# A change to a kernel

A Trainium2 kernel in raw Bass. Each change is traced through the code before it is run; then its result is given, and at the end why.

## The inputs

From the reference program:

~~~python
kernel_name = 'mk_lm_tower_d4_tok_ids768_r4_a88902'
~~~

The reference program's inputs, by name, type and shape:

~~~text
x: int32 [16, 128]
L0_tok_token_emb_table: float32 [119547, 192]
L0_tok_token_type_emb_table: float32 [2, 192]
L0_tok_full_position_emb_table: float32 [128, 192]
L0_attn_Wq: float32 [192, 192]
L0_attn_bq: float32 [192]
L0_attn_Wk: float32 [192, 192]
L0_attn_bk: float32 [192]
L0_attn_Wv: float32 [192, 192]
L0_attn_bv: float32 [192]
L0_ffn_router_w: float32 [16, 192]
L0_ffn_w1: float32 [192, 3072]
L0_ffn_w2: float32 [3072, 192]
L1_attn_norm_w: float32 [192]
L1_attn_norm_b: float32 [192]
L1_attn_in_w: float32 [768, 192]
L1_attn_conv_w: float32 [384, 4]
L1_attn_conv_b: float32 [384]
L1_attn_xproj_w: float32 [44, 384]
L1_attn_dt_w: float32 [384, 12]
L1_attn_dt_b: float32 [384]
L1_attn_A_log: float32 [384, 16]
L1_attn_D: float32 [384]
L1_attn_out_w: float32 [192, 384]
L1_ffn_Wr: float32 [8, 192]
L1_ffn_W1: float32 [8, 768, 192]
L1_ffn_b1: float32 [8, 768]
L1_ffn_W2: float32 [8, 192, 768]
L1_ffn_b2: float32 [8, 192]
L1_ffn_sW1: float32 [768, 192]
L1_ffn_sb1: float32 [768]
L1_ffn_sW2: float32 [192, 768]
L1_ffn_sb2: float32 [192]
L2_attn_w_qkv: float32 [576, 192]
L2_attn_b_qkv: float32 [576]
L2_attn_w_proj: float32 [192, 192]
L2_attn_b_proj: float32 [192]
L2_ffn_P: float32 [8, 192, 16]
L2_ffn_C: float32 [8, 64, 16]
L2_ffn_W1: float32 [8, 64, 16, 32]
L2_ffn_b1: float32 [8, 64, 32]
L2_ffn_W2: float32 [8, 64, 32, 16]
L2_ffn_b2: float32 [8, 64, 16]
L2_ffn_G1: float32 [128, 64]
L2_ffn_g1b: float32 [64]
L2_ffn_G2: float32 [64, 192]
L2_ffn_g2b: float32 [192]
L3_attn_w_qkv: float32 [192, 2304]
L3_attn_scale: float32 [12]
L3_attn_w_out: float32 [768, 192]
L3_attn_b_out: float32 [192]
L3_ffn_switch_w: float32 [192, 8]
L3_ffn_switch_b: float32 [8]
L3_ffn_w1: float32 [8, 192, 768]
L3_ffn_b1: float32 [8, 768]
L3_ffn_w2: float32 [8, 768, 192]
L3_ffn_b2: float32 [8, 192]
~~~

## The kernel

This version passes the check below. Parts that the changes do not touch are left out, as marked.

~~~python
from contextlib import ExitStack
import concourse.bass as bass
from concourse import mybir
F32 = mybir.dt.float32
BF16 = mybir.dt.bfloat16
I32 = mybir.dt.int32
I16 = mybir.dt.int16
BF16_ONE = 0x3F80
ALU = mybir.AluOpType
ACT = mybir.ActivationFunctionType
AX = mybir.AxisListType
P = 128
NB = 16
D = 192
DC = 96
NG = 4
GS = NB // NG
GT = GS * P
T = NB * P
# ... lines 20 to 25 left out
        self.eng, self.sem, self.base, self.n = eng, sem, 0, 0
    def round(self, i, per_round, before=0):
# ... lines 28 to 30 left out
    def end_round(self, before=0):
# ... lines 32 to 35 left out
    def step(self, ins):
        self.n += 1
        ins.then_inc(self.sem, 1)
        self.eng.wait_ge(self.sem, self.base + self.n)
# ... lines 40 to 50 left out
    def sb(self, name, shape, dt=F32):
        return self.ctx.enter_context(self.nc.sbuf_tensor(f"{self.name}_{name}", shape, dt))
    def psum(self, name, shape, dt=F32):
        return self.ctx.enter_context(self.nc.psum_tensor(f"{self.name}_{name}", shape, dt))
    def sem(self, name):
        self.sems.append(self.nc.alloc_semaphore(f"{self.name}_{name}"))
        return self.sems[-1]
# ... lines 58 to 61 left out
def embed_stage(nc, m, a):
    with Stage(nc, "emb") as s:
# ... lines 64 to 71 left out
        ids_in, consts_in, rows_in = s.sem("ids_in"), s.sem("consts_in"), s.sem("rows_in")
# ... lines 73 to 84 left out
        def _(pool):
            pool.wait_ge(ids_in, 16)
            for b in range(NB):
                nc.gpsimd.indirect_dma_start(
                    m.h[:, b, :], None, a["table"],
                    bass.IndirectOffsetOnAxis(ap=ids[:, b:b + 1], axis=0)).then_inc(rows_in, 16)
# ... lines 91 to 96 left out
        def _(v):
# ... lines 98 to 104 left out
            v.wait_ge(rows_in, 16 * NB)
# ... lines 106 to 130 left out
def norm_stage(nc, m, a, name, src=None, router=None, n_routes=0, affine=None, want_xn=False, add_src=False):
    src = m.h if src is None else src
    with Stage(nc, name) as s:
        sq = s.sb("sq", [P, NB, D])
        tot, runs = s.sb("tot", [P, NB]), s.sb("runs", [P, NB, D // 16])
# ... lines 136 to 139 left out
        rows = [s.sb(f"rows{i}", [P, GS, D]) for i in range(2)]
        cols = [s.sb(f"cols{i}", [DC, 2, GT]) for i in range(2)]
        turned = [s.psum(f"turned{i}", [P, 2, 512]) for i in range(2)]
# ... lines 143 to 228 left out
        def _(act):
            act.wait_ge(var_ready, 1)
            nc.scalar.activation(std[:], var[:], ACT.Sqrt).then_inc(std_ready, 1)
            with act.Fori(0, NG // 2) as i:
                for k in range(2):
# ... lines 234 to 237 left out
                    nc.scalar.activation(cols[k][:], turned[k][0:DC], ACT.Copy).then_inc(cols_ready[k], 1)
# ... lines 239 to 247 left out
        def _(pool):
            with pool.Fori(0, NG // 2) as i:
                for k in range(2):
                    g = 2 * i + k
                    if want_xn:
                        pool.wait_ge(rows_ready[k], i + 1)
                        nc.gpsimd.tensor_copy(m.xn[:, bass.ds(g * GS, GS), :], rows[k][:]).then_inc(rows_kept[k], 1)
                    pool.wait_ge(cols_ready[k], i + 1)
                    nc.gpsimd.tensor_copy(m.xt[:, :, bass.ds(g * GT, GT)], cols[k][:]).then_inc(cols_kept[k], 1)
# ... lines 257 to 312 left out
def experts_stage(nc, m, a, name, tiles, func, w1, w2):
    E, NT = len(tiles), sum(tiles)
    NUP = 3
    assert NT % NUP == 0
    with Stage(nc, name) as s:
# ... lines 318 to 329 stand in the diff
        @block.sync
# ... lines 331 to 344 stand in the diff
        @block.tensor
        def _(pe):
            pe.wait_ge(w_in, 32)
            with pe.Fori(0, NG) as g:
                pe.wait_ge(xg_ready, g + 1)
                def up_products(e):
                    for f in range(sum(tiles[:e]), sum(tiles[:e + 1])):
                        pe.wait_ge(h_ready, g * NT + f + 1)
# ... lines 353 to 355 left out
                        last.then_inc(up_ready, 1)
                def down_products(e):
                    f0 = sum(tiles[:e])
                    pe.wait_ge(h_ready, NUP + g * NT + f0 + tiles[e])
# ... lines 360 to 364 left out
                    last.then_inc(dn_ready, 1)
# ... lines 366 to 371 left out
        def _(act):
            act.wait_ge(w_in, 32)
            act.sem_inc(h_ready, NUP)
            with act.Fori(0, NG) as g:
                for e in range(E):
                    act.wait_ge(dn_ready, g * E + max(e - 1, 0))
                    for f in range(tiles[e]):
                        k = sum(tiles[:e]) + f
                        act.wait_ge(up_ready, g * NT + k + 1)
                        nc.scalar.activation(ht[e % 2][:, f, :], up[k % NUP][:], func).then_inc(h_ready, 1)
        @block.vector
        def _(v):
            with v.Fori(0, NG) as g:
                for e in range(E):
                    v.wait_ge(dn_ready, g * E + e + 1)
                    v.wait_ge(dn_added, g * E + e)
                    for t in range(GS):
                        at = m.h[:, bass.ds(g * GS + t, 1), :].rearrange("p a d -> p (a d)")
                        gate = m.gate[:, bass.ds(g * GS + t, 1), e:e + 1].rearrange("p a d -> p (a d)")
                        last = nc.vector.scalar_tensor_tensor(at, dn[e % 2][:, t, 0:D], gate, at, ALU.mult, ALU.add)
                    last.then_inc(dn_added, 1)
E3, F3 = 8, 6
# ... lines 394 to 401 stand in the diff
        w2 = s.sb("w2", [P, E3, W2_COLS])
        sw1 = s.sb("sw1", [DC, 2, F3, P])
        sw2 = s.sb("sw2", [P, F3, D])
        sb1 = s.sb("sb1", [P, F3])
        sb2 = s.sb("sb2", [1, D])
        shared = s.sb("shared", [P, 2, 2, F3, P])
        w1c = [shared[0:KX, i] for i in range(2)]
        w2c = [s.sb(f"w2c{i}", [P, F3 + 1, D]) for i in range(2)]
# ... lines 410 to 415 stand in the diff
        picked_bf = s.sb("picked_bf", [P, E3, NB], BF16)
        upto = s.sb("upto", [P, E3, NB])
        ahead = s.sb("ahead", [P, E3, NB], BF16)
# ... lines 419 to 422 left out
        place = [s.sb(f"place{k}", [P, NB]) for k in range(2)]
        place_i = [s.sb(f"place_i{k}", [P, NB], I32) for k in range(2)]
        share = [s.sb(f"share{k}", [P, NB]) for k in range(2)]
# ... lines 426 to 432 stand in the diff
               s.sb("sht", [P, F3, GT])]
        o = [s.sb(f"o{i}", [P, D]) for i in range(ORING)]
        up = [s.psum(f"up{i}", [P, 512]) for i in range(4)]
# ... lines 436 to 481 stand in the diff
            pool.wait_ge(s_dn, GS)
            for i in range(NT3):
                e = pool.value_load(expert_i[0:1, i:i + 1], min_val=0, max_val=E3 - 1)
                if i >= 1:
                    pool.wait_ge(w2_ready, i)
                if i >= 2:
                    pool.wait_ge(up_ready, 2 * (i - 1))
                nc.gpsimd.tensor_copy(w1c[i % 2].rearrange("k c f p -> k (c f p)"),
                                      w1[:, bass.ds(e, 1), :].rearrange("k a c -> k (a c)")).then_inc(w1_ready, 1)
                pool.wait_ge(w1_ready, i + 1)
# ... lines 492 to 507 stand in the diff
                for f in range(F3):
                    j = g * F3 + f
                    if j >= 4:
                        pe.wait_ge(s_h, j - 3)
# ... lines 512 to 514 left out
                    last.then_inc(s_up, 1)
            def shared_down(g):
                pe.wait_ge(s_h, F3 * (g + 1))
                for t in range(GS):
                    j = g * GS + t
                    if j >= 2:
                        pe.wait_ge(s_added, j - 1)
# ... lines 522 to 525 left out
                    last.then_inc(s_dn, 1)
            def turn(i):
                pe.wait_ge(rows_in[i % XRING], 16 * (i // XRING + 1))
# ... lines 529 to 532 left out
                last.then_inc(turned, 1)
            def up_products(i):
                pe.wait_ge(kept_x, i + 1)
                pe.wait_ge(w1_ready, i + 1)
                if i >= 2:
                    pe.wait_ge(h_ready, 2 * (i - 1))
                for f in range(F3):
# ... lines 540 to 543 left out
                    if f in (3, F3 - 1):
                        last.then_inc(up_ready, 1)
            def down_products(i):
                pe.wait_ge(h_ready, 2 * (i + 1))
                pe.wait_ge(w2_ready, i + 1)
                if i >= 2:
                    pe.wait_ge(o_ready, i - 1)
# ... lines 551 to 553 left out
                last.then_inc(dn_ready, 1)
            pe.wait_ge(split, 1)
# ... lines 556 to 565 left out
            pe.wait_ge(s_added, GS * EARLY)
# ... lines 567 to 574 left out
            pe.wait_ge(h_ready, 2 * NT3)
            pe.wait_ge(o_ready, NT3)
# ... lines 577 to 582 left out
        def _(act):
            def keep_shared(g):
                if g >= 2:
                    act.wait_ge(s_dn, GS * (g - 1))
                for f in range(F3):
                    j = g * F3 + f
                    act.wait_ge(s_up, j + 1)
                    nc.scalar.activation(sht[g % 2][:, f, :], up[j % 4][:], ACT.Relu, bias=sb1[:, f:f + 1])\
                        .then_inc(s_h, 1)
# ... lines 592 to 594 left out
            for i in range(NT3):
                if i >= 2:
                    act.wait_ge(dn_ready, i - 1)
                for half, (f0, f1) in enumerate(((0, 4), (4, F3))):
                    act.wait_ge(up_ready, 2 * i + half + 1)
                    nc.scalar.activation(ht[i % 2][:, f0:f1, :].rearrange("p f t -> p (f t)"),
                                         up[i % 2 * 2 + half][:, 0:(f1 - f0) * P], ACT.Relu).then_inc(h_ready, 1)
            for g in range(EARLY, NG):
                keep_shared(g)
        @block.vector
        def _(v):
            c = Chain(v, dve)
            chosen, gate = m.chosen[:], m.gate[:, :, 0:E3]
# ... lines 608 to 617 stand in the diff
            v.sem_inc(split, 1)
            v.wait_ge(counted, 1)
            c.step(nc.vector.tensor_tensor(upto[:], along(marks[:], 1, by_expert),
# ... lines 621 to 627 left out
            for k in range(2):
                c.step(nc.vector.scalar_tensor_tensor(mine[:], chosen, float(k), slot[:].rearrange("p e t -> p t e"),
                                                      ALU.is_equal, ALU.mult))
                c.step(nc.vector.tensor_reduce(place[k][:], mine[:], AX.X, ALU.add))
                c.step(nc.vector.tensor_copy(place_i[k][:], place[k][:]))
                v.sem_inc(placed, 1)
            ids = [1, NT3, E3]
            c.step(nc.vector.tensor_tensor(past[:], along(tiles[:], 2, ids), along(ends[0:1, :], 1, ids), ALU.is_ge))
            c.step(nc.vector.tensor_reduce(expert[:], past[:], AX.X, ALU.add))
            c.step(nc.vector.tensor_scalar(expert_i[:], expert[:], float(E3 - 1), None, ALU.min))
            v.sem_inc(tiles_known, 1)
# ... lines 639 to 644 stand in the diff
                    v.wait_ge(s_dn, j + 1)
                    nc.vector.scalar_tensor_tensor(m.h[:, j, :], dn[j % 2][:, 0:D], 0.2, m.h[:, j, :],
                                                   ALU.mult, ALU.add).then_inc(s_added, 1)
            def keep_x(i):
                v.wait_ge(turned, i + 1)
                if i >= 2:
                    v.wait_ge(up_ready, 2 * (i - 1))
                nc.vector.tensor_copy(xs[i % 2][0:DC], tr[:, 0:2 * P].rearrange("k (c t) -> k c t", c=2))\
                    .then_inc(kept_x, 1)
            def keep_o(i):
                v.wait_ge(dn_ready, i + 1)
                if i >= ORING:
                    v.wait_ge(stored[i % ORING], 16 * (i // ORING))
                nc.vector.tensor_tensor(o[i % ORING][:], dn[i % 2][:, 0:D], w2c[i % 2][:, F3, :], ALU.add)\
                    .then_inc(o_ready, 1)
            v.wait_ge(cleared, 2)
            for g in range(EARLY):
                add_shared(g)
            keep_x(0)
            for i in range(NT3):
                if i + 1 < NT3:
                    keep_x(i + 1)
                if i:
                    keep_o(i - 1)
            keep_o(NT3 - 1)
# ... lines 670 to 678 stand in the diff
def retention_stage(nc, m, a, scratch):
    with Stage(nc, "ret") as s:
        wq = s.sb("wq", [DC, 2, HG * P])
        wk = s.sb("wk", [DC, 2, HG * P])
# ... lines 683 to 698 left out
        back = s.sb("back", [P, NB, D])
# ... lines 700 to 704 left out
        o_ready, rs_ready, mean_ready = s.sem("o_ready"), s.sem("rs_ready"), s.sem("mean_ready")
        rsq_ready, var_ready, eps_added = s.sem("rsq_ready"), s.sem("var_ready"), s.sem("eps_added")
        std_ready, normed, stored = s.sem("std_ready"), s.sem("normed"), s.sem("stored")
# ... lines 708 to 710 left out
        def _(sp):
# ... lines 712 to 714 left out
            with sp.Fori(0, NB) as b:
                sp.wait_ge(normed, b + 1)
                sp.dma_start(scratch[bass.ds(b, 1)].rearrange("b h s d -> s (b h) d"), o[:]).then_inc(stored, 16)
            sp.wait_ge(stored, 16 * NB)
# ... lines 719 to 721 left out
        def _(pool):
            with pool.Fori(0, NB) as b:
                pool.wait_ge(proj_ready, b)
                nc.gpsimd.tensor_copy(xs[:], m.xt[:, :, bass.ds(b * P, P)]).then_inc(xs_ready, 1)
        @block.tensor
        def _(pe):
# ... lines 728 to 749 left out
            def outputs(b, par):
# ... lines 751 to 757 left out
                last.then_inc(o_ready, 1)
# ... lines 759 to 782 left out
        def _(v):
# ... lines 784 to 791 left out
            def sequence(b, par, more=True):
# ... lines 793 to 802 left out
                v.wait_ge(o_ready, b + 1)
                v.wait_ge(stored, 16 * b)
# ... lines 805 to 825 left out
            v.wait_ge(back_in, 16)
            nc.vector.tensor_tensor(m.h[:], m.h[:], back[:], ALU.add)
CAP = int(1.25 * T / 8)
SLOT_P, SLOT_T = 108, 3
# ... lines 830 to 838 stand in the diff
        w2 = s.sb("w2", [P, E7 * F7, D])
        b1 = s.sb("b1", [P, E7 * F7])
        b2 = s.sb("b2", [P, E7, D])
        base = s.sb("base", [P, E7])
# ... lines 843 to 845 left out
        p_row = s.sb("p_row", [P, T])
        route = s.sb("route", [P, NB, E7], BF16)
        above = [s.sb(f"above{i}", [P, T], BF16) for i in range(N_ABOVE)]
        level = [s.sb(f"level{i}", [P, P], BF16) for i in range(2)]
        count = s.sb("count", [P, NB, E7])
# ... lines 851 to 855 left out
        slot_in, slot_out = s.sb("slot_in", [P, NB], I32), s.sb("slot_out", [P, NB], I32)
        zero = s.sb("zero", [SLOT_P, NB * E7])
        rows = [s.sb(f"rows{i}", [SLOT_P, SLOT_T, D]) for i in range(3)]
        xs = [s.sb(f"xs{i}", [DC, 2, SLOTS]) for i in range(2)]
        ht = [s.sb(f"ht{i}", [P, F7, SLOTS]) for i in range(2)]
        o = [s.sb(f"o{i}", [SLOT_P, SLOT_T, D]) for i in range(2)]
        y = s.sb("y", [P, NB, D])
        up = [s.psum(f"up{i}", [P, 512]) for i in range(2)]
# ... lines 864 to 870 stand in the diff
             "turned copied key_out key_in consts_in zeroed w_in compared counted placed scattered "
             "turned_x kept_x up_ready h_ready dn_ready o_ready dve").split())
        rows_in = [s.sem(f"rows_in{i}") for i in range(3)]
        stored = [s.sem(f"stored{i}") for i in range(2)]
# ... lines 875 to 877 left out
        def _(sp):
# ... lines 879 to 889 left out
            sp.dma_start(w2[:], a["L3_w2"]).then_inc(w_in, 16)
            sp.wait_ge(scattered, 16 * NB)
            for e in range(E7 + 2):
                if e < E7:
                    if e >= 3:
                        sp.wait_ge(turned_x, e - 2)
                    sp.dma_start(rows[e % 3][:].rearrange("p t d -> p (t d)"), x_rows[e]).then_inc(rows_in[e % 3], 16)
                if e >= 2:
                    sp.wait_ge(o_ready, e - 1)
                    sp.dma_start(o_rows[e - 2], o[e % 2][:].rearrange("p t d -> p (t d)"))\
                        .then_inc(stored[e % 2], 16)
        @block.gpsimd
        def _(pool):
# ... lines 903 to 909 stand in the diff
                pool.wait_ge(stored[i], 16 * E7 // 2)
            for b in range(NB):
                nc.gpsimd.indirect_dma_start(y[:, b, :], None, m.out_scratch,
                                             bass.IndirectOffsetOnAxis(ap=slot_out[:, b:b + 1], axis=0))\
                    .then_inc(y_in[b], 16)
        @block.tensor
        def _(pe):
            nc.tensor.transpose(col_ps[0:NB, 0:P], m.prob_max[:], m.ident[:]).then_inc(turned, 1)
            pe.wait_ge(zeroed, 1)
            nc.tensor.matmul(cnt_ps[:, 0:NB * E7], m.ones[0:SLOT_P, :], zero[:], start=True, stop=False)
            for j in range(NB):
                pe.wait_ge(compared, j + 1)
                for t in range(NB):
                    last = nc.tensor.matmul(cnt_ps[:, t * E7:(t + 1) * E7], above[j % N_ABOVE][:, t * P:(t + 1) * P],
# ... lines 924 to 926 left out
            def turn(e):
                pe.wait_ge(rows_in[e % 3], 16 * (e // 3 + 1))
# ... lines 929 to 935 left out
            def up_products(e):
                pe.wait_ge(kept_x, e + 1)
                for f in range(F7):
                    k = e * F7 + f
                    if k >= 2:
                        pe.wait_ge(h_ready, k - 1)
# ... lines 942 to 944 left out
                    last.then_inc(up_ready, 1)
            def down_products(e):
                pe.wait_ge(h_ready, F7 * (e + 1))
                if e >= 2:
                    pe.wait_ge(o_ready, e - 1)
# ... lines 950 to 954 left out
                last.then_inc(dn_ready, 1)
# ... lines 956 to 966 left out
        def _(act):
            act.wait_ge(turned, 1)
            nc.scalar.activation(p_col[:], col_ps[0:NB, 0:P], ACT.Copy).then_inc(copied, 1)
            act.wait_ge(w_in, 64)
            for e in range(E7):
                if e >= 2:
                    act.wait_ge(dn_ready, e - 1)
                for f in range(F7):
                    k = e * F7 + f
                    act.wait_ge(up_ready, k + 1)
                    nc.scalar.activation(ht[e % 2][:, f, :], up[k % 2][:, 0:SLOTS], ACT.Gelu, bias=b1[:, k:k + 1])\
                        .then_inc(h_ready, 1)
        @block.vector
        def _(v):
# ... lines 981 to 1009 left out
            nc.vector.tensor_copy(slot_in[:], rank[:]).then_inc(placed, 1)
# ... lines 1011 to 1016 left out
            def keep_x(e):
                v.wait_ge(turned_x, e + 1)
                if e >= 2:
                    v.wait_ge(up_ready, F7 * (e - 1))
                nc.vector.tensor_copy(xs[e % 2][:], tr[:, :, 0:SLOTS]).then_inc(kept_x, 1)
            def keep_o(e):
                v.wait_ge(dn_ready, e + 1)
                if e >= 2:
                    v.wait_ge(stored[e % 2], 16 * (e // 2))
                nc.vector.tensor_tensor(o[e % 2][:], dn[e % 2][0:SLOT_P, 0:SLOT_T, 0:D],
                                        along(b2[0:SLOT_P, e, :], 1, [SLOT_P, SLOT_T, D]), ALU.add).then_inc(o_ready, 1)
# ... lines 1028 to 1039 left out
SS, SR, SM, SH, SG = 8, 16, 64, 32, 64
SK = 4
ET = P // SH
HT = SM // ET
# ... lines 1044 to 1055 left out
        self.eng, self.sem, self.n = eng, sem, 0
# ... lines 1057 to 1062 left out
    def step(self, ins):
        self.need(self.mark(ins))
# ... lines 1065 to 1080 left out
def codes_stage(nc, m, a):
    with Stage(nc, "cod") as s:
# ... lines 1083 to 1088 left out
        w2 = s.sb("w2", [P, SS * HT, SR])
# ... lines 1090 to 1098 left out
        wp = s.sb("wp", [P, GS * SS * NBLK, 32], BF16)
        total = s.sb("total", [P, GS * SS])
        z_part = [s.sb(f"z_part{i}", [P, 2, GT], BF16) for i in range(NPART)]
# ... lines 1102 to 1108 stand in the diff
        b2 = comb_t[:].rearrange("p h t -> p (h t)")[:, 0:2 * SS * 32].rearrange("p (n r) -> p n r", r=32)
        w1 = wt[1][:].rearrange("p n t -> p (n t)").bitcast(F32).rearrange("p (h f) -> p h f", h=2)
        w1_part = [hp[i][:].rearrange("p j t -> p (j t)").bitcast(BF16).rearrange("p (h f) -> p h f", h=2)
# ... lines 1112 to 1117 left out
        names = ("w_in p_in w1_in w1_split first_ready first_kept zeroed misc_ready misc_kept z_high z_low z_rest_ready z_mid "
                 "shifted exped weighted w_high w_rest w_mid w_low up_ready gate_ready h_ready gated downed "
                 "comb_kept b2_ready dve act_own").split()
        (w_in, p_in, w1_in, w1_split, first_ready, first_kept, zeroed, misc_ready, misc_kept, z_high, z_low, z_rest_ready, z_mid,
# ... lines 1122 to 1141 left out
        def _(pool):
            nc.gpsimd.memset(wp[:], 0.0).then_inc(zeroed, 1)
            pool.wait_ge(zeroed, 1)
            nc.gpsimd.memset(last_h[SG:SG + 1, :], 1.0).then_inc(zeroed, 1)
        @block.tensor
        def _(pe):
# ... lines 1148 to 1170 left out
            def turn_w(g, i, bank, ready):
# ... lines 1172 to 1175 left out
                turned = bank[:].bitcast(BF16)
# ... lines 1177 to 1200 left out
            def unit(g, k, j):
                u = g * UNITS + k * QS + j
                sub, f = QS * (k // HT) + j, code_of(k, j)
                if u >= BANKS:
                    pe.wait_ge(h_ready, u - BANKS + 1)
                nc.tensor.matmul(up[u % BANKS][:], w1r[:, sub, f * P:(f + 1) * P], zr[g % 2][:, sub, :],
                                 start=True, stop=True).then_inc(up_ready, 1)
# ... lines 1208 to 1278 left out
        def _(act):
# ... lines 1280 to 1313 left out
            def unit(g, k, j):
                u, step = g * UNITS + k * QS + j, g * STEPS + k
                sub, f = QS * (k // HT) + j, code_of(k, j)
                act.wait_ge(up_ready, u + 1)
                if step >= HOLD:
                    act.wait_ge(downed, step - HOLD + 1)
                nc.scalar.activation(hp[step % HOLD][:, j, :], up[u % BANKS][:], ACT.Gelu_apprx_tanh,
                                     bias=b1[:, sub * HT + f:sub * HT + f + 1]).then_inc(h_ready, 1)
# ... lines 1322 to 1329 left out
            for i in range(N_W):
# ... lines 1331 to 1338 left out
                if i == 3 * N_W // 4:
                    act.wait_ge(zeroed, 2)
# ... lines 1341 to 1383 left out
        def _(v):
            own = Own(v, dve)
            full = [P, SS, SM]
            maxed, cleared, found, chosen, inverted = ([0] * GS for _ in range(5))
# ... lines 1388 to 1433 left out
            def unit(g, k, j):
                u, step = g * UNITS + k * QS + j, g * STEPS + k
                v.wait_ge(h_ready, u + 1)
# ... lines 1437 to 1513 left out
DI, DS, DT, TAPS = 2 * D, 16, 12, 4
MC = DI // P
MS = 4
MT = MS * P
# ... lines 1518 to 1520 left out
C_ROWS, B_ROW, DT_ROW = (0, 32, 64), 16, 96
CP = 96
# ... lines 1523 to 1533 left out
def mamba_stage(nc, m, a):
    NIT = ROUNDS_M * DS
    with Stage(nc, "mam") as s:
# ... lines 1537 to 1547 left out
        u = [s.sb(f"u{i}", [P, MC, MT]) for i in range(2)]
        dbl = s.sb("dbl", [P, MT])
        c_part = [s.sb(f"c_part{i}", [CP, MT], BF16) for i in range(2)]
        c_mid = s.sb("c_mid", [CP, MT], BF16)
        c_rest = s.sb("c_rest", [CP, MT])
        delta = [s.sb(f"delta{i}", [P, MC, MT]) for i in range(2)]
        du = [s.sb(f"du{i}", [P, MC, MT]) for i in range(2)]
# ... lines 1555 to 1561 stand in the diff
        c_ps = s.psum("c_ps", [P, MT])
        misc = s.psum("misc", [P, MT])
        first_bank = [da[:, c, :] for c in range(MC)] + [ysum[:, c, :] for c in range(MC)] + [c_ps[:], misc[:]]
        names = ("w_in decay_ready padded cleared first_ready first_kept misc_ready misc_kept "
                 "dbl_kept c_rest_ready c_mid_ready c_low b_out exp_soft soft_ready delta_ready "
                 "du_ready drive_ready exp_ready scanned c_ready weighted summed finished").split()
        (w_in, decay_ready, padded, cleared, first_ready, first_kept, misc_ready, misc_kept,
# ... lines 1569 to 1613 left out
        def _(pool):
# ... lines 1615 to 1618 left out
            def c_lowest(r):
                pool.wait_ge(c_mid_ready, r + 1)
                rows = slice(C_ROWS[2], CP)
# ... lines 1622 to 1662 left out
        def _(pe):
# ... lines 1664 to 1681 left out
            def to_dt(r, c, bank, ready):
                pe.wait_ge(dbl_kept, r + 1)
                rows = slice(DT_ROW, DT_ROW + DT)
# ... lines 1685 to 1761 left out
        def _(act):
# ... lines 1763 to 1776 left out
            def mid_c(r):
                act.wait_ge(c_rest_ready, r + 1)
                rows = slice(C_ROWS[2], CP)
                nc.scalar.activation(c_mid[rows, :], c_rest[rows, :], ACT.Copy)
                rows = slice(C_ROWS[1], C_ROWS[2])
                nc.scalar.activation(c_part[r % 2][rows, :], c_rest[rows, :], ACT.Copy).then_inc(c_mid_ready, 1)
# ... lines 1783 to 1790 left out
            def decays(it, c):
# ... lines 1792 to 1794 left out
                if n == 0:
                    act.wait_ge(cleared, MC * r + c + 1)
# ... lines 1797 to 1842 left out
        def _(v):
# ... lines 1844 to 1855 left out
            def weight(it):
# ... lines 1857 to 1859 left out
                nc.vector.tensor_tensor(x[:], x[:], along(c_ps[:], 1, [P, MC, MT]), ALU.mult).then_inc(weighted, 1)
# ... lines 1861 to 1872 left out
            for c in range(MC):
                clear(c, 0).then_inc(cleared, 1)
            for r in range(ROUNDS_M):
                for n in range(DS):
# ... lines 1877 to 1879 left out
                    if n == DS - 1 and r + 1 < ROUNDS_M:
                        v.wait_ge(scanned, MC * (it + 1))
                        for c in range(MC):
                            clear(c, 1 - r % 2).then_inc(cleared, 1)
# ... lines 1884 to 1899 left out
def attention_stage(nc, m, a):
    BH = 3
    with Stage(nc, "att") as s:
# ... lines 1903 to 1954 left out
        def _(pe):
            pe.wait_ge(w_in, 112)
            def scores(b, first=False):
# ... lines 1958 to 1975 left out
                for i in range(HP):
                    for j in range(2):
                        rows = slice(HD3 * j, HD3 * (j + 1))
# ... lines 1979 to 2012 left out
        def _(act):
# ... lines 2014 to 2027 left out
            def back(b, k):
# ... lines 2029 to 2106 left out
def quant_weights_stage(nc, m, a, z):
    with Stage(nc, "qw") as s:
# ... lines 2109 to 2154 left out
        def _(v):
            c = Chain(v, dve)
            nc.vector.tensor_reduce(x_max[:], m.xn[:], AX.XY, ALU.max, apply_absolute_value=True).then_inc(x_maxed, 1)
# ... lines 2158 to 2175 left out
def quant_qkv_stage(nc, m, a, z):
    N = NQ8 // 2
    with Stage(nc, "qq") as s:
# ... lines 2179 to 2186 left out
        maxed, shared, dve, dve2 = (s.sem(n) for n in "maxed shared dve dve2".split())
        taken = [s.sem(f"taken{i}") for i in range(2)]
        turned = [s.sem(f"turned{i}") for i in range(2)]
# ... lines 2190 to 2194 left out
        def _(pool):
            with pool.Fori(0, NB // 2) as i:
                for k in range(2):
                    pool.wait_ge(turned[k], i)
# ... lines 2199 to 2201 left out
            nc.gpsimd.partition_all_reduce(all_max2[:], all_max[:], P, bass.bass_isa.ReduceOp.max).then_inc(shared, 1)
        @block.tensor
        def _(pe):
            with pe.Fori(0, NB // 2) as i:
                for k in range(2):
# ... lines 2207 to 2211 left out
                    last.then_inc(turned[k], 1)
# ... lines 2213 to 2221 left out
        def _(act):
            with act.Fori(0, NB // 2) as i:
                for k in range(2):
                    act.wait_ge(turned[k], i + 1)
# ... lines 2226 to 2261 left out
def quant_heads_stage(nc, m, a, z):
    NH, W = H0, HG * P
    with Stage(nc, "qh") as s:
# ... lines 2265 to 2286 left out
        def _(pool):
            nc.gpsimd.memset(qk8[:], 0.0).then_inc(cleared, 1)
        @block.tensor
        def _(pe):
            def scores(b):
# ... lines 2292 to 2301 left out
                for g in range(HG):
                    for j in range(HJ):
                        rows = slice(32 * j, 32 * j + HD0)
# ... lines 2305 to 2331 left out
        def _(act):
# ... lines 2333 to 2337 left out
            def back(b):
# ... lines 2339 to 2351 left out
        def _(v):
            c = Chain(v, dve)
            v.wait_ge(cleared, 1)
# ... lines 2355 to 2419 left out
def quant_out_stage(nc, m, a, z):
    with Stage(nc, "qo") as s:
# ... lines 2422 to 2432 left out
        w_in, maxed, shared, c8_ready, dve = (s.sem(n) for n in "w_in maxed shared c8_ready dve".split())
        taken = [s.sem(f"taken{i}") for i in range(2)]
        turned = [s.sem(f"turned{i}") for i in range(2)]
# ... lines 2436 to 2443 left out
        def _(pool):
            pool.wait_ge(maxed, 1)
            nc.gpsimd.partition_all_reduce(c_all[:], c_max[:], P, bass.bass_isa.ReduceOp.max).then_inc(shared, 1)
            pool.wait_ge(c8_ready, 1)
            with pool.Fori(0, NB // 2) as i:
                for k in range(2):
                    pool.wait_ge(turned[k], i)
# ... lines 2451 to 2453 left out
        def _(pe):
            with pe.Fori(0, NB // 2) as i:
                for k in range(2):
# ... lines 2457 to 2461 left out
                    last.then_inc(turned[k], 1)
# ... lines 2463 to 2470 left out
        def _(act):
            with act.Fori(0, NB // 2) as i:
                for k in range(2):
                    act.wait_ge(turned[k], i + 1)
# ... lines 2475 to 2521 left out
def consts():
    import numpy as np
    i = np.arange(P)
    c = {
        "ident": np.eye(P, dtype=np.float32),
        "ones": np.ones((P, P), np.float32),
        "earlier": (i[:, None] < i[None, :]).astype(np.float32),
        "decay": (1.0 / (1.0 + np.abs(i[:, None] - i[None, :]).astype(np.float32))).astype(np.float32),
        "mean_w": np.full((P, P), 1.0 / (P * HD0), np.float32),
    }
    c["later"] = (i[None, :] > i[:, None]).astype(np.int16) * BF16_ONE
# ... lines 2533 to 2538 stand in the diff
    for n in range(DS):
        for at in C_ROWS:
            pick[at + n, n] = BF16_ONE
    c["M_pick"] = pick
    c["diag"] = np.where(np.eye(P), BIG, -BIG).astype(np.float32)
    for name, which in (("sel_z", 0), ("sel_w", 1)):
        sel = np.zeros((4, 2 * SR, 4, NPART, len(PAIRS), SR), np.int16)
# ... lines 2546 to 2550 left out
    sel = np.zeros((4, 4, EB, 4, 2, ET, SH), np.int16)
# ... lines 2552 to 2559 left out
def layout(x):
    import numpy as np
    def rows(v):
        return np.broadcast_to(v, (P,) + v.shape).copy()
    def turned(w):
# ... lines 2565 to 2588 left out
    w2 = x["L1_ffn_W2"].transpose(2, 0, 1).reshape(F3, P, E3, D).transpose(1, 2, 0, 3)
# ... lines 2590 to 2667 left out
class Held:
    pass
def tower(nc, a, out, stages):
# ... lines 2671 to 2677 stand in the diff
        m.bf_ident = s.sb("bf_ident", [P, P], BF16)
        m.logits = s.sb("logits", [P, NB, 16])
        m.gate = s.sb("gate", [P, NB, 16])
        m.prob_max = s.sb("prob_max", [P, NB])
# ... lines 2682 to 2689 stand in the diff
        with Stage(nc, "store") as st:
            stored = st.sem("stored")
            block = st.block()
            @block.sync
            def _(sp):
                sp.dma_start(out.rearrange("b s d -> s b d"), m.h[:]).then_inc(stored, 16)
                sp.wait_ge(stored, 16)
# ... lines 2697 to 2708 left out
~~~

## The check

Each version is built for the chip and then run in the instruction-level simulator with its race detector on. The run must end, and the outputs must be finite and agree with the reference within bounds. A version can fail by a data race, a semaphore race, a deadlock, NaN or inf, wrong values, a read of memory that it has not written, or a refusal by the build. The simulator fills memory that was never written with NaN and refuses most reads of bytes that still belong to an earlier tile.

## Change 1, to the kernel above

~~~diff
--- before.py
+++ after.py
@@ -318,12 +318,11 @@
         w1_sb = s.sb("w1", [DC, 2, NT, P])
         w2_sb = s.sb("w2", [P, NT, D])
         xg = s.sb("xg", [DC, 2, GT])
-        zero = s.sb("zero", [P, CLEAR])
         ht = [s.sb(f"ht{i}", [P, max(tiles), GT]) for i in range(2)]
         up = [s.psum(f"up{i}", [P, 512]) for i in range(NUP)]
         dn = [s.psum(f"dn{i}", [P, GS, 256]) for i in range(2)]
         w_in, xg_ready = s.sem("w_in"), s.sem("xg_ready")
-        zeroed, cleared = s.sem("zeroed"), s.sem("cleared")
+        cleared = s.sem("cleared")
         up_ready, h_ready = s.sem("up_ready"), s.sem("h_ready")
         dn_ready, dn_added = s.sem("dn_ready"), s.sem("dn_added")
         block = s.block()
@@ -331,14 +330,11 @@
         def _(sp):
             sp.dma_start(w1_sb[:], a[w1]).then_inc(w_in, 16)
             sp.dma_start(w2_sb[:], a[w2]).then_inc(w_in, 16)
-            sp.wait_ge(zeroed, 1)
-            place = m.slot_scratch.rearrange("(p r) d -> p (r d)", p=P)
-            for i in range(N_CLEAR):
-                sp.dma_start(place[:, i * CLEAR:(i + 1) * CLEAR], zero[:]).then_inc(cleared, 16)
-            sp.wait_ge(cleared, 16 * N_CLEAR)
+            place, fresh = (x.rearrange("(p r) d -> p (r d)", p=P) for x in (m.slot_scratch, a["slot_fresh"]))
+            sp.dma_start(place, fresh).then_inc(cleared, 16)
+            sp.wait_ge(cleared, 16)
         @block.gpsimd
         def _(pool):
-            nc.gpsimd.memset(zero[:], 0.0).then_inc(zeroed, 1)
             with pool.Fori(0, NG) as g:
                 pool.wait_ge(up_ready, g * NT)
                 nc.gpsimd.tensor_copy(xg[:], m.xt[:, :, bass.ds(g * GT, GT)]).then_inc(xg_ready, 1)
@@ -394,8 +390,9 @@
 NT3 = 2 * NB + E3
 KX = DC + 1
 W1_COLS, W2_COLS = 2 * F3 * P, (F3 + 1) * D
-XRING, ORING = 4, 3
-EARLY = 2
+XRING, ORING = 6, 4
+EARLY = 3
+XW = D + 2
 def grouped_stage(nc, m, a):
     with Stage(nc, "gr") as s:
         w1 = s.sb("w1", [KX, E3, W1_COLS])
@@ -410,6 +407,7 @@
         later = s.sb("later", [P, P], BF16)
         marks = s.sb("marks", [P, NB])
         tiles = s.sb("tiles", [1, NT3])
+        homes = s.sb("homes", [P, 2, NB], I32)
         runs = s.sb("runs", [P, E3, NB])
         ones_bf = s.sb("ones_bf", [P, P], BF16)
         picked = s.sb("picked", [P, E3, NB])
@@ -426,7 +424,7 @@
         past = s.sb("past", [1, NT3, E3])
         expert = s.sb("expert", [1, NT3])
         expert_i = s.sb("expert_i", [1, NT3], I32)
-        rows = [s.sb(f"rows{i}", [P, D]) for i in range(XRING)]
+        rows = [s.sb(f"rows{i}", [P, XW]) for i in range(XRING)]
         xs = [s.sb(f"xs{i}", [KX, 2, P]) for i in range(2)]
         ht = [s.sb(f"ht{i}", [P, F3, P]) for i in range(2)]
         sht = [shared[:].rearrange("p a c f t -> p (a c f t)").rearrange("p (f t) -> p f t", f=F3),
@@ -436,46 +434,55 @@
         tr = s.psum("tr", [DC, 512])
         dn = [s.psum(f"dn{i}", [P, 512]) for i in range(2)]
         cnt = s.psum("cnt", [P, 512])
-        brought = [m.xn, w2[:].rearrange("p e c -> p (e c)")[:, 0:NB * D].rearrange("p (t d) -> p t d", d=D)]
+        brought = w2[:].rearrange("p e c -> p (e c)")[:, 0:2 * NB * D].rearrange("p (t k d) -> p t k d", k=2, d=D)
         (const_in, small_in, w1_in, w2_in, placed, tiles_known, counted, split, cleared, scattered, turned, kept_x,
-         w1_ready, w2_ready, up_ready, h_ready, dn_ready, o_ready, s_up, s_h, s_dn, s_added, dve) = (s.sem(n) for n in (
+         homed, w1_ready, w2_ready, up_ready, h_ready, dn_ready, o_ready, s_up, s_h, s_dn, s_added, dve) = (s.sem(n) for n in (
              "const_in small_in w1_in w2_in placed tiles_known counted split cleared scattered turned kept_x "
-             "w1_ready w2_ready up_ready h_ready dn_ready o_ready s_up s_h s_dn s_added dve").split())
+             "homed w1_ready w2_ready up_ready h_ready dn_ready o_ready s_up s_h s_dn s_added dve").split())
         rows_in = [s.sem(f"rows_in{i}") for i in range(XRING)]
         stored = [s.sem(f"stored{i}") for i in range(ORING)]
         back = [s.sem(f"back{b}") for b in range(NB)]
         block = s.block()
-        x_rows = m.slot_scratch[0:NT3 * P].rearrange("(i p) d -> i p d", p=P)
-        o_rows = m.out_scratch[0:NT3 * P].rearrange("(i p) d -> i p d", p=P)
+        x_rows = m.slot_scratch.rearrange("(i p) d -> i p d", p=P)
+        o_rows = m.home_scratch[0:2 * T].rearrange("(t p k) d -> t p k d", p=P, k=2)
         @block.sync
         def _(sp):
             for dst, src in ((later[:].bitcast(I16), "later"), (marks[:], "tile_marks"), (tiles[:], "tile_ids"),
-                             (runs[:], "tile_runs")):
+                             (runs[:], "tile_runs"), (homes[:], "tile_homes")):
                 sp.dma_start(dst, a[src]).then_inc(const_in, 16)
             for dst, src in ((sw1[:], "L1_sw1"), (sw2[:], "L1_sw2"), (sb1[:], "L1_sb1"), (sb2[:], "L1_sb2")):
                 sp.dma_start(dst, a[src]).then_inc(small_in, 16)
             sp.dma_start(w1[:], a["L1_w1"]).then_inc(w1_in, 16)
             sp.dma_start(w2[:], a["L1_w2"]).then_inc(w2_in, 16)
             sp.wait_ge(scattered, 32 * NB)
-            for i in range(NT3 + 3):
-                if i < NT3:
-                    if i >= XRING:
-                        sp.wait_ge(turned, i - XRING + 1)
-                    sp.dma_start(rows[i % XRING][:], x_rows[i]).then_inc(rows_in[i % XRING], 16)
-                if i >= 3:
-                    sp.wait_ge(o_ready, i - 2)
-                    sp.dma_start(o_rows[i - 3], o[i % ORING][:]).then_inc(stored[i % ORING], 16)
+            for i in range(NT3):
+                if i >= XRING:
+                    sp.wait_ge(turned, i - XRING + 1)
+                    sp.wait_ge(stored[(i - XRING) % ORING], 16 * ((i - XRING) // ORING + 1))
+                sp.dma_start(rows[i % XRING][:], x_rows[i]).then_inc(rows_in[i % XRING], 16)
+            sp.wait_ge(w2_ready, NT3)
+            for i in range(ORING):
+                sp.wait_ge(stored[i], 16 * len(range(i, NT3, ORING)))
+            for b in range(NB):
+                sp.dma_start(brought[:, b], o_rows[b]).then_inc(back[b], 16)
         @block.gpsimd
         def _(pool):
+            def send(i):
+                pool.wait_ge(o_ready, i + 1)
+                to = rows[i % XRING][:, D:D + 1].bitcast(I32)
+                nc.gpsimd.indirect_dma_start(m.home_scratch, bass.IndirectOffsetOnAxis(ap=to, axis=0),
+                                             o[i % ORING][:], None).then_inc(stored[i % ORING], 16)
             for x in xs:
                 nc.gpsimd.memset(x[DC:KX], 1.0).then_inc(cleared, 1)
             pool.wait_ge(cleared, 2)
             for k in range(2):
+                if k:
+                    pool.wait_ge(homed, k)
                 pool.wait_ge(placed, k + 1)
                 for b in range(NB):
                     nc.gpsimd.indirect_dma_start(m.slot_scratch,
                                                  bass.IndirectOffsetOnAxis(ap=place_i[k][:, b:b + 1], axis=0),
-                                                 m.xn[:, b, :], None).then_inc(scattered, 16)
+                                                 m.xw[:, b, :], None).then_inc(scattered, 16)
             pool.wait_ge(tiles_known, 1)
             pool.wait_ge(w1_in, 16)
             pool.wait_ge(w2_in, 16)
@@ -492,16 +499,11 @@
                 if i >= 2:
                     pool.wait_ge(dn_ready, i - 1)
                     pool.wait_ge(o_ready, i - 1)
+                    send(i - 2)
                 nc.gpsimd.tensor_copy(w2c[i % 2][:].rearrange("p f d -> p (f d)"),
                                       w2[:, bass.ds(e, 1), :].rearrange("p a c -> p (a c)")).then_inc(w2_ready, 1)
-            pool.wait_ge(w2_ready, NT3)
-            for i in range(ORING):
-                pool.wait_ge(stored[i], 16 * len(range(i, NT3, ORING)))
-            for b in range(NB):
-                for k in range(2):
-                    nc.gpsimd.indirect_dma_start(brought[k][:, b, :], None, m.out_scratch,
-                                                 bass.IndirectOffsetOnAxis(ap=place_i[k][:, b:b + 1], axis=0))\
-                        .then_inc(back[b], 16)
+            for i in range(NT3 - 2, NT3):
+                send(i)
         @block.tensor
         def _(pe):
             def shared_up(g):
@@ -608,10 +610,12 @@
             by_expert, by_tile = [P, E3, NB], [P, NB, E3]
             def flat(x):
                 return x.rearrange("p e t -> p (e t)")
+            home = m.xw[:, :, D].bitcast(I32)
             c.step(nc.vector.memset(ones_bf[:], 1.0))
             c.step(nc.vector.tensor_scalar(picked[:], chosen.rearrange("p t e -> p e t"), 1.5, None, ALU.is_lt))
             c.step(nc.vector.tensor_copy(picked_bf[:], picked[:]))
-            v.wait_ge(const_in, 64)
+            v.wait_ge(const_in, 80)
+            c.step(nc.vector.tensor_copy(home, homes[:, 0, :]))
             c.step(nc.vector.tensor_tensor_scan(flat(upto[:]), flat(runs[:]), flat(picked[:]), 0.0, ALU.mult, ALU.add))
             c.step(nc.vector.tensor_tensor(ahead[:], upto[:], picked[:], ALU.subtract))
             c.step(nc.vector.tensor_copy(total[:], upto[:, :, NB - 1]))
@@ -639,6 +643,8 @@
             for k in range(2):
                 c.step(nc.vector.scalar_tensor_tensor(mine[:], chosen, float(k), gate, ALU.is_equal, ALU.mult))
                 c.step(nc.vector.tensor_reduce(share[k][:], mine[:], AX.X, ALU.add))
+            v.wait_ge(scattered, 16 * NB)
+            nc.vector.tensor_copy(home, homes[:, 1, :]).then_inc(homed, 1)
             def add_shared(g):
                 for t in range(GS):
                     j = g * GS + t
@@ -670,9 +676,9 @@
             for g in range(EARLY, NG):
                 add_shared(g)
             for b in range(NB):
-                v.wait_ge(back[b], 32)
+                v.wait_ge(back[b], 16)
                 for k in range(2):
-                    c.step(nc.vector.scalar_tensor_tensor(m.h[:, b, :], brought[k][:, b, :], share[k][:, b:b + 1],
+                    c.step(nc.vector.scalar_tensor_tensor(m.h[:, b, :], brought[:, b, k], share[k][:, b:b + 1],
                                                           m.h[:, b, :], ALU.mult, ALU.add))
 H0, HD0 = 12, 16
 HG, HJ = 3, 4
@@ -830,9 +836,6 @@
 SLOTS = SLOT_P * SLOT_T
 E7, F7 = 8, 6
 N_ABOVE = 3
-N_SLOTS = max(E7 * SLOTS + T, NT3 * P)
-N_CLEAR = 6
-CLEAR = N_SLOTS * D // P // N_CLEAR
 def switch_stage(nc, m, a):
     with Stage(nc, "sw") as s:
         w1 = s.sb("w1", [DC, 2, E7 * F7, P])
@@ -864,7 +867,7 @@
         tr = s.psum("tr", [DC, 2, 512])
         dn = [s.psum(f"dn{i}", [P, 4, 256]) for i in range(2)]
         col_ps, cnt_ps = up[0], up[1]
-        x_rows = m.slot_scratch[0:E7 * SLOTS].rearrange("(e p t) d -> e p (t d)", p=SLOT_P, t=SLOT_T)
+        x_rows = m.switch_scratch[0:E7 * SLOTS].rearrange("(e p t) d -> e p (t d)", p=SLOT_P, t=SLOT_T)
         o_rows = m.out_scratch[0:E7 * SLOTS].rearrange("(e p t) d -> e p (t d)", p=SLOT_P, t=SLOT_T)
         (turned, copied, key_out, key_in, consts_in, zeroed, w_in, compared, counted, placed, scattered,
          turned_x, kept_x, up_ready, h_ready, dn_ready, o_ready, dve) = (s.sem(n) for n in (
@@ -903,7 +906,8 @@
             nc.gpsimd.memset(zero[:], 0.0).then_inc(zeroed, 1)
             pool.wait_ge(placed, 1)
             for b in range(NB):
-                nc.gpsimd.indirect_dma_start(m.slot_scratch, bass.IndirectOffsetOnAxis(ap=slot_in[:, b:b + 1], axis=0),
+                nc.gpsimd.indirect_dma_start(m.switch_scratch,
+                                             bass.IndirectOffsetOnAxis(ap=slot_in[:, b:b + 1], axis=0),
                                              m.xn[:, b, :], None).then_inc(scattered, 16)
             pool.wait_ge(placed, 2)
             for i in range(2):
@@ -1102,7 +1106,7 @@
         comb_t = s.sb("comb_t", [P, 2, GT])
         last_h = s.sb("last_h", [SG + 1, GT])
         best = m.logits[:].rearrange("p t e -> p (t e)").rearrange("p (n k) -> p n k", k=8)
-        spare = m.xn[:].rearrange("p t d -> p (t d)")
+        spare = m.xw[:].rearrange("p t d -> p (t d)")[:, 0:NB * D]
         lg = spare[:, 0:GS * SS * SM].rearrange("p (n e) -> p n e", e=SM)
         z = spare[:, GS * SS * SM:GS * SS * SM + 2 * GT].rearrange("p (h t) -> p h t", h=2)
         z_rest = ex[:].rearrange("p n e -> p (n e)")[:, GS * SS * SM - 2 * GT:].rearrange("p (h t) -> p h t", h=2)
@@ -1555,7 +1559,7 @@
         b_rows = s.sb("b_rows", [P, RING, PIECE, MT])
         st = [s.sb(f"st{i}", [P, MC, MT]) for i in range(N_ST)]
         ys = s.sb("ys", [P, 2, MC, MT])
-        spare = m.xn[:].rearrange("p t d -> p (t d)").rearrange("p (k c t) -> p k c t", k=2, t=MT)
+        spare = m.xw[:].rearrange("p t d -> p (t d)")[:, 0:NB * D].rearrange("p (k c t) -> p k c t", k=2, t=MT)
         zs, soft = spare[:, 0], spare[:, 1]
         da = s.psum("da", [P, MC, MT])
         ysum = s.psum("ysum", [P, MC, MT])
@@ -2533,6 +2537,11 @@
     c["tile_marks"] = np.broadcast_to(np.arange(NB, dtype=np.float32) * P, (P, NB)).copy()
     c["tile_ids"] = np.arange(NT3, dtype=np.float32)[None]
     c["tile_runs"] = np.broadcast_to((np.arange(NB) > 0).astype(np.float32), (P, E3, NB)).copy()
+    c["tile_homes"] = np.broadcast_to((2 * (i[:, None, None] + P * np.arange(NB)[None, None, :])
+                                       + np.arange(2)[None, :, None]), (P, 2, NB)).astype(np.int32).copy()
+    fresh = np.zeros((NT3 * P, XW), np.float32)
+    fresh.view(np.int32)[:, D] = 2 * T + np.arange(NT3 * P)
+    c["slot_fresh"] = fresh
     c["slot_base"] = np.broadcast_to(np.arange(E7, dtype=np.float32) * SLOTS, (P, E7)).copy()
     c["slot_trash"] = (E7 * SLOTS + i[:, None] + P * np.arange(NB)[None, :]).astype(np.float32)
     pick = np.zeros((CP, DS, P), np.int16)
@@ -2671,7 +2680,8 @@
     m = Held()
     with Stage(nc, "held") as s:
         m.h = s.sb("h", [P, NB, D])
-        m.xn = s.sb("xn", [P, NB, D])
+        m.xw = s.sb("xw", [P, NB, XW])
+        m.xn = m.xw[:, :, 0:D]
         m.xt = s.sb("xt", [DC, 2, T])
         m.ident = s.sb("ident", [P, P])
         m.ones = s.sb("ones", [P, P])
@@ -2682,8 +2692,11 @@
         m.chosen = s.sb("chosen", [P, NB, 8])
         m.scratch = nc.dram_tensor("heads_scratch", [NB, H0, P, HD0], F32).ap()
         m.b_scratch = nc.dram_tensor("b_scratch", [2, DS, MT], F32).ap()
-        m.slot_scratch = nc.dram_tensor("slot_scratch", [N_SLOTS, D], F32).ap()
-        m.out_scratch = nc.dram_tensor("out_scratch", [N_SLOTS, D], F32).ap()
+        m.slot_scratch = nc.dram_tensor("slot_scratch", [NT3 * P, XW], F32).ap()
+        m.home_scratch = nc.dram_tensor("home_scratch", [2 * T + NT3 * P, D], F32).ap()
+        m.switch_scratch = m.slot_scratch.rearrange("r d -> (r d)")[0:(E7 * SLOTS + T) * D]\
+            .rearrange("(r d) -> r d", d=D)
+        m.out_scratch = nc.dram_tensor("out_scratch", [E7 * SLOTS, D], F32).ap()
         m.key_scratch = nc.dram_tensor("key_scratch", [NB, P], F32).ap()
         for stage in stages:
             stage(nc, m, a)
~~~

### Trace

1. Hunks in order.
   - experts_stage: `zero`, its memset and `zeroed` go. One DRAM copy of `a["slot_fresh"]` fills `m.slot_scratch`, and `cleared` counts to 16.
   - Constants: XRING 4 to 6, ORING 3 to 4, EARLY 2 to 3, new XW = 194.
   - grouped_stage, buffers: `homes` is added, `rows` widens to XW, `brought` becomes one view of `w2`, `homed` is added, and `o_rows` views `home_scratch`.
   - SP: a fifth constant load. The loop only loads rows and also waits on `stored`. At the end come 16 plain loads into `brought`.
   - Pool: `send(i)` scatters `o` by an index taken from `rows`. The scatter source is `m.xw`. The gathers at the end go.
   - Vector: `home` is written twice, `const_in` is waited to 80 and `back` to 16.
   - switch_stage uses `switch_scratch`. Codes and mamba take `spare` from `m.xw`.
   - Host constants and DRAM sizes change. `m.xn` becomes a slice of `m.xw`.

2. Clearing. `place` is [128, 40*194] = [128, 7760] and `fresh` flattens the same way from [5120, 194]. SP waits for `cleared` 16 inside the stage. `zeroed` loses its wait and its memset together. Nothing is left hanging here.

3. Do indices survive the trip? `homes[p,k,t]` = 2*(p+128t)+k, at most 4095. The copy to `home` is int32 to int32, exact below 2^24. Unused slots carry 2T + row, from 4096 to 9215, and `home_scratch` has 4096 + 5120 = 9216 rows. The indices are unique within one scatter, which the Trainium skill's DMA page demands. `o_rows` reads row (t*128+p)*2+k, the same formula.

4. The second home write. Vector waits `scattered` at 256, then writes `home` and increments `homed`. Pool's k = 1 wave waits `homed` 1, so no increment of the second wave can help meet that 256. Both sides are ordered. `const_in` reaches 5*16 = 80.

5. Is every byte of `m.xw[:, b, :]` written before the scatter reads it? Columns 0 to 191 are `xn` and column 192 is `home`. No printed line writes column 193 before this stage. It is carried as raw bytes through `slot_scratch` into `rows[:, 193]`. Printed users take `rows[:, D:D+1]`; the transpose lines 529 to 532 are left out, but they are unchanged and were written for D columns. So, as far as the printed lines show, this is unwritten padding moved by a DMA. It remains a possible objection, since no line closes it.

6. Rings. SP at i = 6 waits `turned` 1 and `stored[0]` 16, which is send(0). At i = 20 it waits `stored[2]` at 16*(14//4+1) = 64: sends 2, 6, 10, 14. At i = 39 it waits for send(33), `stored[1]` at 144: sends 1, 5, ..., 33 are nine. Thus the index column is free before reload. keep_o(4) waits `stored[0]` 16, so `o[0]` is free, and sends 0 and 4 are never in flight together.

7. Could that cycle? send(i-6) is issued in Pool's trip i-4, needing `o_ready` i-5. keep_o(i-6) comes after keep_x(i-4), which needs row tile i-4, loaded before i. keep_o(i) needs send(i-4), from Pool's trip i-2, which needs `o_ready` i-3. Both point backwards. The rows read by send(i) are ordered by `rows_in`, `turned`, `kept_x` and so on to `o_ready` i+1. No cycle shows in the printed waits.

8. The tail. SP waits `w2_ready` 40, then each `stored`: 10 sends per ring slot, 160. Only then does it write `brought` over `w2`; 2*16*192 = 6144 of 8*7*192 = 10752 elements. Vector waits `back[b]` 16, one DMA each.

9. EARLY = 3. `shared` is [P, 2, 2, 6, 128], 3072 elements per partition. `sht[0]` is the whole of it (6*512 = 3072), and `w1c[i] = shared[0:KX, i]` is its halves on partitions 0 to 96. Which groups use `sht[0]` early? With EARLY = 2, group 0 used `sht[0]` and group 1 used `sht[1]`; group 2 came after the tile loop. With 3, group 2 also runs early, in `sht[2 % 2]` = `sht[0]`. ScalarE's early loop is in lines 592 to 594, left out, but its later loop is `for g in range(EARLY, NG)`. The tensor engine also waits `s_added, GS * EARLY` = 12 before the tiles, so group 2 must be kept early.

10. What holds Pool off? `pool.wait_ge(s_dn, GS)`, unchanged, is s_dn >= 4: only group 0's down products. Trip 0 then has no `w2_ready` or `up_ready` wait and copies expert weights into `w1c[0]`. ScalarE in keep_shared(2) waits `act.wait_ge(s_dn, GS * (g - 1))`, also 4, then `s_up` 13 and up, and writes `sht[0][:, f, :]`. For f = 0, 1, 2 that is elements 0 to 1535, exactly the half that is `w1c[0]`.

11. Does another wait order the two? Pool's earlier waits are `tiles_known`, the weight loads, `placed`, `homed` and `cleared`; none follows group 2. ScalarE waits on none of Pool's `w1_ready`. The tensor engine's reads of `sht[0]` for group 2 need `s_h` 18 and likewise have no link to Pool's copy. Trip 1 writes `w1c[1]`, elements 1536 to 3071, after `w2_ready` 1, which does not follow group 2 either. Two engines write the same SBUF bytes with no order; the values would be spoiled too.

12. Remaining places. `switch_scratch` needs 4640*192 = 890,880 elements, and 5120*194 = 993,280 exist. `out_scratch` shrinks to 2592 rows; the lines that form `slot_out` are left out, so its bound cannot be judged. `spare` takes 3072 contiguous elements of 3104. SBUF growth in grouped_stage is about 2.5 KiB, and the total cannot be formed.

13. Weighing. The unordered writes to `shared` exist on every schedule, because both sides are released by the same s_dn value 4. The unwritten column 193 comes earlier in time but is only copied, so it ranks as possible. The forecast is a data race in grouped_stage between Pool's copy into `w1c` and ScalarE's group 2 in `sht[0]`.

Verdict before the run: it fails with a data race (chance of passing: 5 in 100).

### Result

The version read memory that it had not written, or went out of bounds.

~~~text
RuntimeError: Attempt to read data for sbuf tensor held_xw (id: 7) accessed memory that's partially uninitialized
~~~

## Trying a fix

Step 5 found it: `held_xw` is partially uninitialized in column 193, which the scatter of `m.xw[:, b, :]` reads. A repair must write `D + 1:XW` before `placed`. The race of steps 9 to 11 is mended too: Pool must wait for `s_dn` 12.

~~~diff
--- before.py
+++ after.py
@@ -487,5 +487,5 @@
             pool.wait_ge(w1_in, 16)
             pool.wait_ge(w2_in, 16)
-            pool.wait_ge(s_dn, GS)
+            pool.wait_ge(s_dn, GS * EARLY)
             for i in range(NT3):
                 e = pool.value_load(expert_i[0:1, i:i + 1], min_val=0, max_val=E3 - 1)
@@ -612,4 +612,5 @@
                 return x.rearrange("p e t -> p (e t)")
             home = m.xw[:, :, D].bitcast(I32)
+            c.step(nc.vector.memset(m.xw[:, :, D + 1:XW], 0.0))
             c.step(nc.vector.memset(ones_bf[:], 1.0))
             c.step(nc.vector.tensor_scalar(picked[:], chosen.rearrange("p t e -> p e t"), 1.5, None, ALU.is_lt))
~~~

The memset completes in the vector chain before `placed` rises, so both scatter waves read 194 written columns. `s_dn` 12 follows every read of group 2 from `sht[0]`, and those products precede the tile products, so Pool's later start closes no cycle. No space is added. Left-out early loops, the bound of `slot_out` and the SBUF total remain the main risks; they weigh less than the two faults closed. Chance of passing: 82 in 100.

The patched version passed the check.

The run confirms both edits together, not on a chip; neither was tested alone. The memset cures the unwritten read. The wait gives up the overlap of Pool's first `w1c[0]` copy with group 2. "A repair must write `D + 1:XW`" is too strong: `XW = D + 1` would do. So is "Pool must wait for `s_dn` 12", since `EARLY = 2` also removes that race. That group 2 runs early rests partly on left-out loops.

## Why change 1 failed

The deciding rule comes from the check: the bytes that a DMA reads from an SBUF source have to be wholly written, even if nobody uses them. Before the change the scatter took `m.xn[:, b, :]` from a tile of exactly D columns, so no padding was read.

The second fault was not shown by a run. Its rule is that the down products of an early group that shares bytes with `w1c` have to finish before Pool's first copy into those bytes. With `EARLY = 2` only group 0 did, and `s_dn` GS covered it.

For the unwritten column only the checker objects, as far as the printed lines show. On a chip the word would travel through `slot_scratch` to `rows`, and no printed line uses it there. `switch_scratch` views the same DRAM bytes, and the lines that would show what becomes of its unfilled slots are partly left out.

The trace in hindsight. Step 13 went wrong: "The unwritten column 193 comes earlier in time but is only copied, so it ranks as possible." Step 5 had the fact in hand but treated a copied word as perhaps exempt. The check lists "a read of memory that it has not written" with no exception for DMA. The read comes on every schedule and before any expert tile, so it should have ranked first.

The second fault, steps 9 to 11, stands on the printed waits once group 2 runs early, and the recount agrees: 3 * 512 = 2 * 6 * 128 = 1536 elements. No run showed it, as the first one stopped at the unwritten read. The patched version keeps `EARLY = 3` and holds Pool until `s_dn` 12, after group 2's down products, so its pass does not test whether the race would have been reported.

To carry over. When a tile is widened to carry an extra field, count the written columns against the full width that a whole-row DMA reads. A padding column that the DMA reads and nothing has written fails this check even when no consumer uses it.
